# A change to a kernel

A Trainium2 kernel in Tile. Each change is traced through the code before it is run; then its result is given, and at the end why.

## The kernel

This version passes the check below. Parts that the changes do not touch are left out, as marked.

~~~python
from contextlib import ExitStack, contextmanager
import concourse.bass as bass
import concourse.tile as tile
from concourse import mybir
from concourse.masks import make_identity
from concourse._compat import with_exitstack
F32 = mybir.dt.float32
U8 = mybir.dt.uint8
U32 = mybir.dt.uint32
AF = mybir.ActivationFunctionType
ALU = mybir.AluOpType
AX = mybir.AxisListType
PSUM = bass.MemoryType.PSUM
ET = mybir.EngineType
P = 128
D = 256
NB = 2
S = 64
# ... lines 19 to 23 left out
_ROW = [
    ("l0x_bo", 256), ("l0a_ow", 256), ("l0a_ob", 256), ("l1x_bo", 256), ("l1a_b", 32),
    ("l2x_bo", 256), ("l2t_qkvb", 768),
    ("l2t_pb", 256), ("l3x_b2", 256), ("l3f_bg", 8),
# ... lines 28 to 37 stand in the diff
    at, places = 0, {}
    for name, n in columns:
        places[name] = (at, n)
# ... lines 41 to 43 left out
COL, N_COL = _places(_COL)
SMALL, N_SMALL = _places(_SMALL)
@with_exitstack
def tile_perceiver(ctx: ExitStack, tc: tile.TileContext, i: dict, out: bass.AP):
    nc = tc.nc
    const = ctx.enter_context(tc.tile_pool(name="const", bufs=1))
    xpool = ctx.enter_context(tc.tile_pool(name="x", bufs=2))
    tok = ctx.enter_context(tc.tile_pool(name="tok", bufs=2))
    small = ctx.enter_context(tc.tile_pool(name="small", bufs=4))
    wpool = ctx.enter_context(tc.tile_pool(name="w", bufs=1))
    def stage_pool(**given):
        return tc.tile_pool(reuse_waits="tile", **given)
    psum_now = {"split": None, "scope": ctx.enter_context(ExitStack())}
    @contextmanager
    def psum(pairs, singles):
        if psum_now["split"] != (pairs, singles):
            scope = psum_now["scope"]
            scope.close()
            psum_now.update(
                split=(pairs, singles),
                a=scope.enter_context(stage_pool(name="ps_a", bufs=pairs, space=PSUM)),
                b=scope.enter_context(stage_pool(name="ps_b", bufs=singles, space=PSUM)),
            )
        yield
    def bank():
        return psum_now["b"].tile([P, 512], F32, tag="b", name="bank")
    def two_banks():
        return psum_now["a"].tile([P, 1024], F32, tag="a", name="two_banks")
    def stat(n=1, name="stat"):
        return small.tile([P, n], F32, tag=f"s{n}", bufs=12 if n == 1 else 4, name=name)
    turn = [0]
# ... lines 75 to 92 left out
    W_BUFS = {"w8": 6, "w4": 4, "w2": 6}
    def weight(name, index=None):
        src = i[name] if index is None else i[name][index]
        size = 4
        for n in src.shape[1:]:
            size *= n
        tag = "w2" if size <= 2048 else "w4" if size <= 4096 else "w8"
        t = wpool.tile(list(src.shape), F32, tag=tag, bufs=W_BUFS[tag], name=f"{name}_sb")
        nc.sync.dma_start(t, src)
        return t
# ... lines 103 to 110 left out
    l1f_b2 = const.tile([8, D], F32, name="l1f_b2")
    l3f_b2 = const.tile([8, D], F32, name="l3f_b2")
    nc.scalar.dma_start(cols, i["cols"])
    nc.scalar.dma_start(ctx_gb, i["ctx_gb"])
    def row(name):
        at, n = ROW[name]
        return rows[:, at : at + n]
    def col(name, k=0):
        at, _ = COL[name]
        return cols[:, at + k : at + k + 1]
    def router(name, c):
        at, n = SMALL[name]
        return routers[:, c, at : at + n]
    ident = const.tile([P, P], F32, name="ident")
# ... lines 125 to 129 left out
    ones = const.tile([P, P], F32, name="ones")
# ... lines 131 to 135 left out
        channel_multiplier=1,
# ... lines 137 to 139 left out
        channel_multiplier=-1,
# ... lines 141 to 149 left out
    place = const.tile([P, 1], F32, name="place")
    nc.gpsimd.iota(
        place, pattern=[[0, 1]], base=0, channel_multiplier=1,
        allow_small_or_imprecise_dtypes=True,
    )
    bits = const.tile([P, 7], F32, name="bits")
# ... lines 156 to 161 left out
    iota8 = const.tile([P, 8], F32, name="iota8")
    nc.gpsimd.iota(
        iota8, pattern=[[1, 8]], base=0, channel_multiplier=0,
        allow_small_or_imprecise_dtypes=True,
# ... lines 166 to 168 left out
        nc.scalar.activation(junk, behind, func, scale=0.0)
    def rstd_of(var, n=1, then=None, bias=eps, scale=1.0):
        root, r = stat(n, "root"), stat(n, "rstd")
        nc.scalar.activation(root, var, AF.Sqrt, bias=bias, scale=scale)
# ... lines 173 to 176 left out
    def layernorm(src, name="xl", tag="xl", twice=False, then=None):
        st = stat(6, "bn_st")
        nc.vector.bn_stats(st, src)
        mv = stat(2, "bn_mv")
        nc.vector.bn_aggr(mv, st)
        if twice:
            r = rstd_of(mv[:, 1:2], 1, then, eps_twice, 1.0 + LN_EPS)
        else:
            r = rstd_of(mv[:, 1:2], 1, then)
        t = tok.tile([P, D], F32, tag=tag, name=name)
        nc.vector.tensor_scalar(t, src, mv[:, 0:1], r, ALU.subtract, ALU.mult)
        return t
    def transposed(src, n, pool=tok, tag="xT", name="xT"):
        t = pool.tile([P, n, P], F32, tag=tag, name=name)
        for at in range(0, n, 4):
            m = min(4, n - at)
            ps = bank()
            for c in range(m):
                nc.tensor.transpose(
                    ps[:, c * P : (c + 1) * P], src[:, (at + c) * P : (at + c + 1) * P], ident
                )
            evacuate(t[:, at : at + m, :].rearrange("p c t -> p (c t)"), ps[:, : m * P])
        return t
    def accumulate(dst, pairs):
        for k, (lhsT, rhs) in enumerate(pairs):
            nc.tensor.matmul(dst, lhsT, rhs, start=(k == 0), stop=(k == len(pairs) - 1))
    def residual(x, ps, bias=None):
        base = x
        if bias is not None:
            base = tok.tile([P, D], F32, tag="xb", name="x_bias")
            nc.gpsimd.tensor_tensor(base, x, bias, ALU.add)
        new = xpool.tile([P, D], F32, tag="x", name="x_new")
        nc.vector.tensor_tensor(new, ps, base, ALU.add)
        return new
    @contextmanager
    def in_written_order():
        traced = nc.cur_bb.bb.instructions
        first = len(traced)
        last = {}
# ... lines 216 to 232 left out
    def later(work=None):
        if waiting:
            waiting.pop()()
        if work is not None:
            waiting.append(work)
    def gate(xT, name, bias=None):
        ps = bank()
        accumulate(ps[:, :8], [(xT[:, c, :], router(name, c)) for c in range(2)])
        lg = stat(8, "logits")
# ... lines 242 to 245 left out
        best = stat(8, "best")
        nc.vector.max(best, lg)
        diff, th, w = stat(name="g_d"), stat(name="g_t"), stat(2, "top_w")
        nc.vector.tensor_tensor(diff, best[:, 0:1], best[:, 1:2], ALU.subtract)
        nc.scalar.activation(th, diff, AF.Tanh, scale=0.5)
        at = small.tile([P, 8], U32, tag="at", name="at")
        nc.vector.max_index(at, best, lg)
        atf = stat(8, "atf")
        nc.vector.tensor_copy(atf, at)
        nc.vector.tensor_scalar(w[:, 0:1], th, 0.5, 0.5, ALU.mult, ALU.add)
        nc.vector.tensor_scalar(w[:, 1:2], th, -0.5, 0.5, ALU.mult, ALU.add)
        comb, second = stat(8, "comb"), stat(8, "second")
        nc.vector.tensor_scalar(comb, iota8, atf[:, 0:1], w[:, 0:1], ALU.is_equal, ALU.mult)
# ... lines 259 to 272 stand in the diff
        def add(self, hT, w2, e):
            ps = bank()
            accumulate(ps[:, :D], [(hT[:, f, :], w2[:, f, :]) for f in range(w2.shape[1])])
            new = xpool.tile([P, D], F32, tag="x", name="x_new")
            nc.vector.scalar_tensor_tensor(
                new, ps[:, :D], self.comb[:, e : e + 1], self.x, ALU.mult, ALU.add
            )
            self.x = new
    def features(xT, w, at, n):
        ps = bank()
        for f in range(n):
            accumulate(
                ps[:, f * P : (f + 1) * P],
                [(w[:, c, (at + f) * P : (at + f + 1) * P], xT[:, c, :]) for c in range(2)],
            )
        return ps
    half = [slice(64 * n, 64 * n + 64) for n in range(2)]
    def context_values(ps, w, b, t, us=(0, 1)):
# ... lines 291 to 299 left out
    class NarrowKeys:
        def __init__(self, v_pool, bk):
            self.kT = {}
            self.v = v_pool.tile([P, NB, 2, 4, D], F32, name="n_v")
            self.bk = bk
        def room(self, pool, pieces):
            for c, b in pieces:
                self.kT[c, b] = pool.tile([P, 2, 512], F32, name=f"n_kT{c}{b}")
# ... lines 308 to 334 left out
        def evict_keys(self, dst, src, bias):
            evacuate_bias(dst, src, bias)
        def evict_values(self, dst, src):
            evacuate(dst, src)
    class NarrowKeysAhead(NarrowKeys):
        def evict_keys(self, dst, src, bias):
            nc.scalar.activation(dst, src, AF.Identity, bias=bias, scale=1.0)
        def evict_values(self, dst, src):
            nc.scalar.copy(dst, src)
# ... lines 344 to 351 stand in the diff
        xh = pool.tile([P, NB, 2, 4, CD + 1], F32, name="xh")
        cx_dram = i["ctx"].rearrange("p (b n t) d -> p b n t d", b=NB, n=2)
        wv = pool.tile([CH + 1, 2, D], F32, name="l0x_wv")
        m8 = pool.tile([64, NB, 512], U8, name="m8")
        for n in range(2):
            nc.scalar.dma_start(m8[32 * n : 32 * n + 1], i["mask"][n : n + 1])
        wk = weight("l0x_wk")
        wlkv = weight("l0x_wlkv")
        wq = weight("l0x_wq")
# ... lines 361 to 370 left out
        kv1.wv, kv1.wk = weight("l1x_wv"), weight("l1x_wk")
# ... lines 372 to 396 left out
        parts = list(enumerate((slice(0, P), half[0])))
# ... lines 398 to 584 left out
        for part in range(2):
# ... lines 586 to 589 left out
        ps = bank()
# ... lines 591 to 664 left out
        turn_u(d)
        heads_of(d)
        ps = bank()
# ... lines 668 to 674 stand in the diff
        wq, wkv, wo = weight("l0a_wq"), weight("l0a_wkv"), weight("l0a_wo")
        xl = layernorm(x, twice=True, then=AF.Exp)
        xlT = pool.tile([P, 2, P], F32, name="l0a_xT")
# ... lines 678 to 681 left out
        base = tok.tile([P, D], F32, tag="xb", name="x_bias")
        nc.gpsimd.tensor_tensor(base, x, row("l0a_ob"), ALU.add)
        steps(fill[1], 2)
        ps = bank()
# ... lines 686 to 691 left out
        ps = features(xlT, wkv, 0, 1)
        kT = pool.tile([P, P], F32, name="l0a_kT")
        nc.scalar.copy(kT, ps[:, :P])
        ps = features(xlT, wq, 0, 4)
# ... lines 696 to 701 left out
        ps = bank()
# ... lines 703 to 723 left out
        ps = bank()
# ... lines 725 to 733 left out
        ps = bank()
# ... lines 735 to 749 left out
    with psum(2, 4), stage_pool(name="l0f", bufs=2) as pool:
        with in_written_order():
            xl = layernorm(x, then=AF.Gelu)
            steps(fill[3], 1)
            xlT = transposed(xl, 2)
            steps(fill[3])
        mix = Mix(x, gate(xlT, "l0f"))
# ... lines 757 to 766 left out
    def narrow_attention(pool, att, x, wq, bq, bv, kv, gap, tail=()):
# ... lines 768 to 771 left out
        at = COL[bq][0]
# ... lines 773 to 779 left out
        sc, p, total, pT, part = {}, {}, {}, {}, {}
# ... lines 781 to 816 left out
        def turn(u, k):
            t = u % 4
            pT[u, k] = att.tile(
                [P, 4, P], F32, tag=f"pT{t}{k}", bufs=1 if 2 * k + 1 <= t else 2,
                name="pT",
            )
            ps = bank()
            for kc in range(4):
                nc.tensor.transpose(
                    ps[:, kc * P : (kc + 1) * P],
                    p[u][:, (4 * k + kc) * P : (4 * k + kc + 1) * P], ident,
                )
            return ps
# ... lines 830 to 835 left out
        def spread(g):
            rinv = stat(4, "rinv")
            nc.vector.reciprocal(rinv, total[g])
            wide = att.tile([P, 4, 32], F32, tag="wide", bufs=2, name="wide")
            nc.gpsimd.tensor_copy(wide, rinv.unsqueeze(2).to_broadcast([P, 4, 32]))
            return wide
        def weigh(g, k, wide=None):
            b, c, _ = units[4 * g]
# ... lines 844 to 854 left out
        def first_half(g, po):
            part[g] = att.tile([P, 2 * P], F32, tag="part", bufs=2, name="part")
            nc.vector.tensor_copy(part[g], po[:, : 2 * P])
            own = part[g][:, P:]
# ... lines 859 to 861 left out
        def heads_of(g):
            b, c, _ = units[4 * g]
            own = att.tile([P, P], F32, tag="own", bufs=2, name="own")
# ... lines 865 to 869 left out
        with in_written_order():
            steps(gap, 3)
            xlT = transposed(layernorm(x, then=AF.Exp), 2)
# ... lines 873 to 880 left out
            for r in range(rounds):
                g, k = r // 2 - 1, r % 2
                mine, other = 2 * r, 2 * r + 1
                more = r + 1 < rounds
                if g >= 0 and k == 0:
                    wide = spread(g)
# ... lines 887 to 905 left out
                ps = turn(other, 1)
                take(other, 1, ps, nc.vector)
                if g >= 0 and k:
                    heads_of(g)
                if r == rounds - 2:
                    steps(tail, 1)
            g = rounds // 2 - 1
            wide = spread(g)
            first_half(g, weigh(g, 0, wide))
            second_half(g, weigh(g, 1))
            steps(tail, 1)
# ... lines 917 to 923 stand in the diff
        name="l1x_att", bufs=3
    ) as att:
        wq, wo = weight("l1x_wq"), weight("l1x_wo")
        oT = narrow_attention(
            pool, att, x, wq, "l1x_bq", "l1x_bv", kv1, kv1.keys(1, 1), fill[0]
        )
# ... lines 930 to 937 stand in the diff
        ps = bank()
        accumulate(ps[:, :32], [(xlT[:, c, :], router("l1a", c)) for c in range(2)])
        steps(fill[1], 1)
        steps(fill[2], 1)
# ... lines 942 to 950 left out
        nc.vector.tensor_reduce(nm, w, AX.X, ALU.max, negate=True)
        nc.scalar.activation(w, w, AF.Exp, bias=nm, scale=1.0, accum_out=tot)
# ... lines 953 to 955 left out
        width = 32
        for k in range(6):
            src, far = skew[k % 2], 1 << k
            width = min(width + far, S)
# ... lines 960 to 965 left out
            for r, dst in places:
                nc.vector.tensor_scalar(
                    dst, src[r, PAD : PAD + width], unset[r, k : k + 1], None, ALU.mult
                )
                nc.vector.scalar_tensor_tensor(
                    dst, src[r, PAD - far : PAD - far + width], bits[r, k : k + 1], dst,
# ... lines 972 to 974 left out
        ps = bank()
        nc.tensor.matmul(ps[:, :D], bandT[:, 0, :], xl, start=True, stop=True)
# ... lines 977 to 1001 stand in the diff
        wq, wk, wv, wo = (weight(f"l2x_w{n}") for n in "qkvo")
        crows = pool.tile([P, 16, CD], F32, name="l2x_ctx")
        nc.sync.dma_start(crows, i["ctx"])
        with in_written_order():
            last = kv3.values(1, 2)
            steps(last, 2)
            xlT = transposed(layernorm(x, then=AF.Exp), 2)
            steps(last)
        qT = pool.tile([P, 8, P], F32, name="l2x_qT")
        for at in (0, 4):
            ps = features(xlT, wq, at, 4)
# ... lines 1013 to 1019 left out
        for at in (0, 4):
# ... lines 1021 to 1043 left out
        for j in range(8):
            uT = att.tile([CH, 2, 2, NB, S], F32, name="l2x_uT", bufs=2)
            for b in range(NB):
# ... lines 1047 to 1095 left out
                later(finish)
        later()
        last_part()
# ... lines 1099 to 1105 stand in the diff
        kv3.wk = weight("l3x_wk")
        wqkv = weight("l2t_qkv")
        w_gate, w_val = weight("l2t_gate"), weight("l2t_val")
        w_proj, w_projT = weight("l2t_proj"), weight("l2t_projT")
        w_out = weight("l2t_pw")
        LR, NS_STEPS, STEPS = 0.1, 5, 2
# ... lines 1112 to 1114 left out
        nc.gpsimd.tensor_scalar(eye_a, ident, NS_A, 1.0, ALU.mult, ALU.mult)
        def act(tag, name, bufs=1):
# ... lines 1117 to 1156 left out
        with in_written_order():
            fill = [kv3.keys(0, 0), kv3.keys(0, 1)]
            steps(fill[0], 3)
            xlT = transposed(layernorm(x), 2)
# ... lines 1161 to 1177 left out
        ps = bank()
# ... lines 1179 to 1188 left out
        def opened(w, inT, more=(), ps=None, feats=range(8)):
            if ps is None:
                ps = two_banks()
            for f in feats:
                terms = [(w[:, c, f * P : (f + 1) * P], inT[:, c, :]) for c in range(2)]
                terms += [(chunk(rows_, f), e) for rows_, e in more]
                for k, (lhsT, rhs) in enumerate(terms):
                    nc.tensor.matmul(
                        chunk(ps, f), lhsT, rhs, start=(f % 4 == 0 and k == 0), stop=False,
                        skip_group_check=True,
                    )
            return ps
# ... lines 1201 to 1220 left out
        parts = [slice(0, 512), slice(512, 1024)]
        def hidden(a, bps, sig, s, hT, then=None, olds=None):
            b = bps
            for r in parts:
                if olds:
                    nc.vector.tensor_tensor(olds[0][:, r], a[:, r], olds[0][:, r], ALU.add)
                    nc.scalar.activation(sig[:, r], olds[0][:, r], AF.Sigmoid)
                else:
                    nc.scalar.activation(sig[:, r], a[:, r], AF.Sigmoid)
            if then is not None:
                table_for(then, sig[:, 1023:1024])
            if olds:
                for r in parts:
                    nc.vector.tensor_tensor(olds[1][:, r], bps[:, r], olds[1][:, r], ALU.add)
                a, b = olds
            for r in parts:
                nc.vector.tensor_tensor(s[:, r], a[:, r], sig[:, r], ALU.mult)
                nc.vector.tensor_tensor(hT[:, r], b[:, r], s[:, r], ALU.mult)
        def over_features(dst, one, two, n=8):
# ... lines 1240 to 1249 left out
            def __init__(self, name, gram, m, part):
                self.name, self.m = name, m
                self.n = nsp.tile([P, P], F32, tag=f"{name}_n", bufs=1, name="ns_n0")
                nc.scalar.copy(self.n, gram)
                junk = nsp.tile([P, P], F32, tag="j", bufs=1, name="ns_junk")
                nc.vector.scalar_tensor_tensor(
                    junk, gram, 1.0, m, ALU.mult, ALU.mult, accum_out=part
                )
# ... lines 1258 to 1313 left out
        for step in range(STEPS):
# ... lines 1315 to 1356 left out
            part = nsp.tile([P, 3], F32, name="part")
# ... lines 1358 to 1407 left out
        hT = act("h", "h")
        hidden(a, bps, act("sg1", "sig"), act("s", "s"), hT)
        ps = bank()
# ... lines 1411 to 1414 left out
        ps = bank()
        for c in range(2):
            accumulate(
                chunk(ps, c),
                [(w_proj[:, f, c * P : (c + 1) * P], chunk(hT, f)) for f in range(8)]
                + [(chunk(old["y"], c), chunk(cross, k)) for k, old in enumerate(past)],
            )
        oT = pool.tile([P, D], F32, tag="dp0", name="l2t_oT")
        nc.scalar.copy(oT, ps[:, :D])
# ... lines 1424 to 1454 stand in the diff
        ps = features(oT, w1, 0, 4)
        hT = pool.tile([P, 4, P], F32, name="l3x_hT")
        for f in range(4):
            nc.vector.tensor_scalar(
                hT[:, f, :], ps[:, f * P : (f + 1) * P], col("l3x_b1", f), 0.0, ALU.add, ALU.max
            )
# ... lines 1461 to 1468 stand in the diff
        z = pool.tile([P, 2, P], F32, name="l3a_z")
        a = pool.tile([P, 2, P], F32, name="l3a_a")
        u = pool.tile([P, 2, P], F32, name="l3a_u")
        h = pool.tile([P, 2, P], F32, name="l3a_h")
        nbz = stat(2, "l3a_nbz")
# ... lines 1474 to 1476 left out
        for c in range(2):
            nc.scalar.activation(
                z[:, c, :], psz[:, c * P : (c + 1) * P], AF.Sigmoid, bias=col("l3a_bz", c), scale=1.0
            )
            nc.scalar.activation(
                a[:, c, :], psz[:, c * P : (c + 1) * P], AF.Sigmoid, bias=nbz[:, c : c + 1],
                scale=-1.0,
            )
            nc.vector.scalar_tensor_tensor(
                u[:, c, :], psh[:, c * P : (c + 1) * P], col("l3a_bh", c), z[:, c, :],
# ... lines 1487 to 1489 left out
        for c in range(2):
            for b in range(NB):
                r = slice(b * S, (b + 1) * S)
                nc.vector.tensor_tensor_scan(
                    h[:, c, r], a[:, c, r], u[:, c, r], 0.0, ALU.mult, ALU.add
                )
        ps = bank()
# ... lines 1497 to 1527 stand in the diff
    g = {k: np.asarray(v) for k, v in inputs.items()}
    def rows_first(w, p=128):
        *lead, r, n = w.shape
        k = len(lead)
        w = w.reshape(*lead, r // p, p, n)
        return w.transpose(*range(k), k + 1, k, k + 2)
    def column(v):
        return v.reshape(-1, 128).T
    def two_parts(w):
        return np.stack([w[:128], np.concatenate([w[128:], w[128:]])], axis=1)
    def turned(w):
        return np.roll(w.reshape(*w.shape[:-1], -1, 128), 64, axis=-1).reshape(w.shape)
    def both(w):
        parts = [v.reshape(*v.shape[:-1], -1, 128) for v in (w, turned(w))]
        return np.stack(parts, axis=-2).reshape(*w.shape[:-1], -1)
# ... lines 1543 to 1549 left out
    ctx = g["ctx_768"].reshape(2048, 192)
# ... lines 1551 to 1599 left out
    a["l3x_wq"] = rows_first(both(g[p + "Wq"]))
# ... lines 1601 to 1605 left out
    a["l3a_wz"] = rows_first(g[p + "Wz"].T)
    a["l3a_wh"] = rows_first(g[p + "Wh"].T)
    p = "L3_ffn_"
    a["l3f_w0"] = rows_first(g[p + "W0"])
# ... lines 1610 to 1615 stand in the diff
            g["L3_ffn_Wg"], g["L1_attn_W"].T,
        ],
        axis=1,
    ))
    row = {
# ... lines 1621 to 1623 left out
        "l2t_pb": g["L2_attn_proj_b"], "l3x_b2": g["L3_xattn_b2"], "l3f_bg": g["L3_ffn_bg"],
    }
    a["rows"] = np.concatenate([row[name] for name, _ in _ROW])
    by_head = lambda n: np.stack([np.tile(g[f"L2_attn_{m}_{n}"], 8) for m in ("qn", "kn")], axis=1)
    twice = lambda v: np.concatenate([v, v]).reshape(128, 1)
    col = {
        "l0x_lg": column(g["L0_xattn_ln_l_g"]), "l0x_lb": column(g["L0_xattn_ln_l_b"]),
        "l0x_cg": two_parts(g["L0_xattn_ln_x_g"][:, None])[:, :, 0],
        "l0x_cb": two_parts(g["L0_xattn_ln_x_b"][:, None])[:, :, 0],
# ... lines 1633 to 1644 stand in the diff
def kernel(**inputs):
    import concourse.bacc as _bacc
    from concourse.bass_utils import run_bass_kernel_spmd as _run
    nc = _bacc.Bacc("TRN2", target_bir_lowering=False, num_devices=1)
    arrays, args = {}, {}
    for name, a in layout(inputs).items():
        arrays[f"in_{name}_dram"] = a
        args[name] = nc.dram_tensor(
            f"in_{name}_dram", a.shape, mybir.dt.from_np(a.dtype), kind="ExternalInput"
        ).ap()
    out = nc.dram_tensor("out_0_dram", (128, 256), F32, kind="ExternalOutput").ap()
# ... lines 1656 to 1659 left out
~~~

## The check

Each version is built for the chip and then run in the instruction-level simulator with its race detector on. The run must end, and the outputs must be finite and agree with the reference within bounds. A version can fail by a data race, a semaphore race, a deadlock, NaN or inf, wrong values, a read of memory that it has not written, or a refusal by the build. The simulator fills memory that was never written with NaN and refuses most reads of bytes that still belong to an earlier tile. Tile gives a tile its slot at its first write; tiles of one tag take their slots in the order in which the code first writes them, while other ready work may be reordered; a deadlock over slots is found when the kernel is built.

## Change 1, to the kernel above

~~~diff
--- before.py
+++ after.py
@@ -28,10 +28,9 @@
 ]
 _COL = [
     ("l0x_lg", 2), ("l0x_lb", 2), ("l0x_cg", 2), ("l0x_cb", 2), ("l0x_qg", 1), ("l0x_kg", 1), ("l0a_w", 2), ("l0a_b", 2),
-    ("l1x_bq", 4), ("l1x_bk", 4), ("l1x_bv", 2), ("l1f_b1", 64),
+    ("l1x_bq", 4), ("l1x_bk", 4), ("l1x_bv", 2),
     ("l3x_bq", 4), ("l3x_bk", 4), ("l3x_bv", 2), ("l3x_b1", 4), ("l3a_bz", 2), ("l3a_bh", 2),
     ("l2t_scale", 2), ("l2t_bias", 2),
-    ("l3f_b0", 64), ("l3f_b1", 64),
 ]
 _SMALL = [("l0f", 8), ("l1f", 8), ("l2f", 8), ("l3f", 8), ("l1a", 32)]
 def _places(columns):
@@ -259,14 +258,6 @@
         nc.vector.tensor_scalar(second, iota8, atf[:, 1:2], w[:, 1:2], ALU.is_equal, ALU.mult)
         nc.vector.tensor_tensor(comb, comb, second, ALU.add)
         return comb
-    def expert_bias(x, comb, b2):
-        ps = bank()
-        nc.tensor.transpose(ps[0:8, :P], comb, ident)
-        cT = tok.tile([8, P], F32, tag="cT", name="cT")
-        nc.vector.tensor_copy(cT, ps[0:8, :P])
-        ps = bank()
-        nc.tensor.matmul(ps[:, :D], cT, b2, start=True, stop=True)
-        return residual(x, ps[:, :D])
     class Mix:
         def __init__(self, x, comb):
             self.x, self.comb = x, comb
@@ -344,8 +335,310 @@
     def steps(work, n=9):
         for _, _ in zip(range(n), work):
             pass
-    ahead = ExitStack()
-    kv1 = NarrowKeysAhead(ahead.enter_context(stage_pool(name="l1x_v", bufs=1)), "l1x_bk")
+    SLOTS, OVER = 64, 4
+    class Counting:
+        def __init__(self, pool, biases=None):
+            def made(n, name):
+                return pool.tile([P, n], F32, name=name)
+            self.count = made(P, "count1")
+            nc.gpsimd.iota(
+                self.count, pattern=[[1, P]], base=1, channel_multiplier=0,
+                allow_small_or_imprecise_dtypes=True,
+            )
+            self.upto = made(P, "upto")
+            nc.gpsimd.affine_select(
+                out=self.upto, in_=ones, pattern=[[1, P]], compare_op=ALU.is_ge, fill=0.0,
+                base=0, channel_multiplier=-1,
+            )
+            self.p = made(1, "pcol")
+            nc.gpsimd.iota(
+                self.p, pattern=[[0, 1]], base=0, channel_multiplier=1,
+                allow_small_or_imprecise_dtypes=True,
+            )
+            if biases is None:
+                return
+            self.p32 = made(1, "pmod")
+            for k, src in ((5, self.p), (6, self.p32)):
+                nc.vector.scalar_tensor_tensor(
+                    self.p32, bits[:, k : k + 1], -float(1 << k), src, ALU.mult, ALU.add
+                )
+            self.own = pool.tile([P, 8, SLOTS], F32, name="own_e")
+            nc.vector.tensor_scalar(
+                self.own.rearrange("p e s -> p s e"),
+                iota8.unsqueeze(1).to_broadcast([P, SLOTS, 8]), self.p32, None, ALU.is_equal,
+            )
+            self.biases = made(512, "bs")
+            nc.sync.dma_start(self.biases, i[biases])
+    class Shelf:
+        def __init__(self, name, order, place, more=None):
+            self.name, self.order, self.place, self.more = name, order, place, more
+            self.at = {}
+        def room(self, tag, n):
+            if tag == "more":
+                return self.more.tile([P, n], F32, name="more_w")
+            return wpool.tile([P, n], F32, tag=tag, bufs=W_BUFS[tag], name=f"{self.name}_w_sb")
+        def whole(self, t, wide):
+            return lambda c, f: t[:, c * wide + f.start : c * wide + f.stop]
+        def load(self, r):
+            for n in self.order:
+                src = i[f"{self.name}_w{n}"]
+                _, _, chunks, wide = src.shape
+                for j in range(2):
+                    t = self.room(self.place(r, j, n), chunks * wide)
+                    nc.sync.dma_start(t, src[2 * r + j].rearrange("p c f -> p (c f)"))
+                    self.at[r, j, n] = self.whole(t, wide)
+        def fetch(self, blocks, index, index2):
+            for j, n in blocks:
+                src = i[f"{self.name}_w{n}"]
+                _, _, chunks, wide = src.shape
+                tag = self.place(OVER, j, n)
+                parts = 2 if tag == "halves" else 1
+                ts = []
+                for k in range(parts):
+                    size = chunks * wide // parts
+                    t = self.room(tag if parts == 1 else "w4" if size > 512 else "w2", size)
+                    if size == 512:
+                        nc.gpsimd.memset(t, 0.0)
+                    at = index[:, j : j + 1] if parts == 1 else index2[:, j, k : k + 1]
+                    nc.gpsimd.indirect_dma_start(
+                        t, None, src.rearrange("e p (k c) f -> (e p k) (c f)", k=parts),
+                        bass.IndirectOffsetOnAxis(ap=at, axis=0),
+                        bounds_check=8 * P * parts - 1, oob_is_err=False,
+                    )
+                    ts.append(self.whole(t, wide))
+                each = chunks // parts
+                self.at[OVER, j, n] = lambda c, f, ts=ts, each=each: ts[c // each](c % each, f)
+    def experts(name, kind, x, consts, shelf, blocks, pool, acc, bias=None, b2=None, fill=()):
+        count = consts.count
+        table = AF.Gelu if kind == "gelu" else AF.Silu
+        width = 512 if kind == "gated" else 1024
+        from_slot = pool.tile([P, OVER + 1, P], F32, name="from_slot")
+        over, over_w = (pool.tile([P, P], F32, name=n) for n in ("over", "over_w"))
+        own_over = pool.tile([P, P], F32, name="own_over")
+        to_slot = pool.tile([P, 8, SLOTS], F32, name="to_slot")
+        slot_w = pool.tile([P, 8, SLOTS], F32, name="slot_w")
+        xg, hT, y = {}, {}, {}
+        def columns(r):
+            n = 4 if r == OVER else 2
+            return [slice(k * P // n, (k + 1) * P // n) for k in range(n)]
+        def opened(r):
+            ps = two_banks()
+            low, high = slice(0, 512), slice(512, 1024)
+            if kind == "both":
+                other = two_banks()
+                parts = [
+                    (ps[:, low], 1, low, 0), (other[:, low], 0, low, 2),
+                    (ps[:, high], 1, high, 1), (other[:, high], 0, high, 3),
+                ]
+            else:
+                parts = [(ps[:, low], 1, low, 0), (ps[:, high], 1, high, 1)]
+            if kind != "gated":
+                mine = own_over if r == OVER else consts.own[:, 2 * r : 2 * r + 2].rearrange(
+                    "p e s -> p (e s)"
+                )
+                for part, _, _, k in parts:
+                    e = slice(32 * k, 32 * k + 8)
+                    nc.tensor.matmul(
+                        part, mine[e], consts.biases[e], start=True, stop=False,
+                        skip_group_check=True,
+                    )
+            return parts
+        def hidden(r, parts):
+            prod = pool.tile([P, width], F32, name="m_prod", bufs=2)
+            g = None if kind == "gelu" else pool.tile([P, width], F32, name="m_g")
+            for k, (part, n, f, _) in enumerate(parts):
+                for c in range(2):
+                    for j, s in enumerate(columns(r)):
+                        nc.tensor.matmul(
+                            part[s], xg[r][:, c, s], shelf.at[r, j, n](c, f),
+                            start=(kind == "gated" and c == 0), stop=(c == 1),
+                            skip_group_check=True,
+                        )
+                if kind == "gelu":
+                    nc.scalar.activation(prod[:, f], part, AF.Gelu)
+                elif k % 2 == 0:
+                    nc.scalar.activation(g[:, f], part, AF.Silu)
+                else:
+                    f = parts[k - 1][2]
+                    nc.vector.tensor_tensor(prod[:, f], part, g[:, f], ALU.mult)
+            hT[r] = pool.tile([P, width // P, P], F32, name="m_hT", bufs=2)
+            return prod
+        def gather(r):
+            ps = bank()
+            pick = over if r == OVER else to_slot[:, 2 * r : 2 * r + 2].rearrange("p e s -> p (e s)")
+            for c in range(2):
+                nc.tensor.matmul(
+                    ps[:, c * P : (c + 1) * P], xl[:, c * P : (c + 1) * P], pick,
+                    start=True, stop=True,
+                )
+            if r == OVER:
+                nc.tensor.transpose(ps[:, 2 * P : 3 * P], over_w, ident)
+            xg[r] = pool.tile([P, 2, P], F32, name="m_xg", bufs=2)
+            nc.scalar.copy(xg[r].rearrange("p c s -> p (c s)"), ps[:, : 2 * P])
+            if r == OVER:
+                nc.vector.tensor_copy(from_slot[:, OVER], ps[:, 2 * P : 3 * P])
+        def turn(r, prod, k):
+            ps = bank()
+            for f in range(4):
+                nc.tensor.transpose(
+                    ps[:, f * P : (f + 1) * P], prod[:, (4 * k + f) * P : (4 * k + f + 1) * P],
+                    ident,
+                )
+            dst = hT[r][:, 4 * k : 4 * k + 4].rearrange("p f s -> p (f s)")
+            if k or kind == "gated":
+                nc.vector.tensor_copy(dst, ps)
+            else:
+                nc.scalar.copy(dst, ps)
+        def out_of(r):
+            ps = bank()
+            last = width // P - 1
+            for f in range(last + 1):
+                for j, s in enumerate(columns(r)):
+                    nc.tensor.matmul(
+                        ps[s, :D], hT[r][:, f, s], shelf.at[r, j, 2](f, slice(0, D)),
+                        start=(f == 0), stop=(f == last),
+                    )
+            y[r] = pool.tile([P, D], F32, name="m_y", bufs=2)
+            nc.scalar.copy(y[r], ps[:, :D])
+        def scatter(r):
+            nc.tensor.matmul(
+                acc, from_slot[:, r], y[r], start=(b2 is None and r == 0), stop=(r == OVER),
+                skip_group_check=True,
+            )
+        steps(fill, 1)
+        xl = layernorm(x, then=table)
+        xlT = transposed(xl, 2)
+        ps = bank()
+        accumulate(ps[:, :8], [(xlT[:, c, :], router(name, c)) for c in range(2)])
+        sums = opened(0)
+        steps(fill, 1)
+        lg, best = stat(8, "logits"), stat(8, "best")
+        if bias is None:
+            nc.vector.tensor_copy(lg, ps[:, :8])
+        else:
+            nc.vector.tensor_tensor(lg, ps[:, :8], bias, ALU.add)
+        nc.vector.max(best, lg)
+        at = small.tile([P, 8], U32, tag="at", name="at")
+        nc.vector.max_index(at, best, lg)
+        atf = stat(8, "atf")
+        nc.vector.tensor_copy(atf, at)
+        first, second, mask = (pool.tile([P, 8], F32, name=f"m_m{k}") for k in range(3))
+        nc.vector.tensor_scalar(first, iota8, atf[:, 0:1], None, ALU.is_equal)
+        nc.vector.scalar_tensor_tensor(mask, iota8, atf[:, 1:2], first, ALU.is_equal, ALU.add)
+        diff, th, w = stat(name="g_d"), stat(name="g_t"), stat(2, "top_w")
+        nc.vector.tensor_tensor(diff, best[:, 0:1], best[:, 1:2], ALU.subtract)
+        nc.scalar.activation(th, diff, AF.Tanh, scale=0.5)
+        ps = bank()
+        nc.tensor.matmul(ps[:, :8], consts.upto, mask, start=True, stop=True)
+        nc.tensor.matmul(ps[:, 8:16], ones, mask, start=True, stop=True)
+        steps(fill, 1)
+        pos, number = (pool.tile([P, 8], F32, name=n) for n in ("m_pos", "m_number"))
+        nc.vector.tensor_tensor(pos, ps[:, :8], mask, ALU.mult)
+        def slots_of(es):
+            n = es.stop - es.start
+            nc.vector.tensor_tensor(
+                to_slot[:, es], count[:, :SLOTS].unsqueeze(1).to_broadcast([P, n, SLOTS]),
+                pos[:, es].unsqueeze(2).to_broadcast([P, n, SLOTS]), ALU.is_equal,
+            )
+        slots_of(slice(0, 2))
+        nc.scalar.copy(number, ps[:, 8:16])
+        gather(0)
+        steps(fill)
+        slots_of(slice(2, 8))
+        nc.vector.tensor_scalar(w[:, 0:1], th, 0.5, 0.5, ALU.mult, ALU.add)
+        nc.vector.tensor_scalar(w[:, 1:2], th, -0.5, 0.5, ALU.mult, ALU.add)
+        nc.vector.tensor_scalar(second, iota8, atf[:, 1:2], None, ALU.is_equal)
+        comb = stat(8, "comb")
+        nc.vector.tensor_scalar(comb, first, w[:, 0:1], None, ALU.mult)
+        nc.vector.scalar_tensor_tensor(comb, second, w[:, 1:2], comb, ALU.mult, ALU.add)
+        nc.gpsimd.tensor_tensor(
+            slot_w, to_slot, comb.unsqueeze(2).to_broadcast([P, 8, SLOTS]), ALU.mult
+        )
+        def plan_blocks():
+            mine, upto_e, off = (pool.tile([P, 8], F32, name=f"m_n{k}") for k in range(3))
+            nc.vector.tensor_scalar(mine, number, SLOTS + 32.0, None, ALU.is_gt)
+            nc.vector.scalar_tensor_tensor(
+                mine, number, float(SLOTS), mine, ALU.is_gt, ALU.add
+            )
+            nc.vector.tensor_tensor_scan(upto_e, ones[:, :8], mine, 0.0, ALU.mult, ALU.add)
+            ends = pool.tile([P, 4, 8], F32, name="m_ends")
+            expert = stat(4, "expert")
+            nc.vector.tensor_tensor(
+                ends, upto_e.unsqueeze(1).to_broadcast([P, 4, 8]),
+                count[:, :4].unsqueeze(2).to_broadcast([P, 4, 8]), ALU.is_lt,
+            )
+            nc.vector.tensor_reduce(expert, ends, AX.X, ALU.add)
+            index = small.tile([P, 4], U32, tag="index", bufs=1, name="index")
+            nc.vector.tensor_scalar(index, expert, float(P), consts.p, ALU.mult, ALU.add)
+            row_at = stat(4, "row_at")
+            nc.vector.tensor_scalar(row_at, expert, float(P), consts.p, ALU.mult, ALU.add)
+            index2 = small.tile([P, 4, 2], U32, tag="index2", bufs=1, name="index2")
+            for k in range(2):
+                nc.vector.tensor_scalar(
+                    index2[:, :, k], row_at, 2.0, float(k), ALU.mult, ALU.add
+                )
+            shelf.fetch(blocks, index, index2)
+            if kind != "gated":
+                nc.vector.tensor_scalar(
+                    own_over.rearrange("p (k s) -> p k s", k=4),
+                    expert.unsqueeze(2).to_broadcast([P, 4, 32]), consts.p32, None, ALU.is_equal,
+                )
+            nc.vector.tensor_tensor(off, upto_e, mine, ALU.subtract)
+            nc.vector.tensor_scalar(off, off, 32.0, -float(SLOTS), ALU.mult, ALU.add)
+            nc.vector.tensor_tensor(off, off, pos, ALU.add)
+            nc.vector.scalar_tensor_tensor(off, pos, float(SLOTS), off, ALU.is_gt, ALU.mult)
+            place_over = stat(2, "place_over")
+            for k, m in enumerate((first, second)):
+                nc.vector.scalar_tensor_tensor(
+                    mine, m, 1.0, off, ALU.mult, ALU.mult, accum_out=place_over[:, k : k + 1]
+                )
+            one_w = pool.tile([P, P], F32, name="one_w")
+            nc.vector.tensor_scalar(over, count, place_over[:, 0:1], None, ALU.is_equal)
+            nc.vector.tensor_scalar(over_w, over, w[:, 0:1], None, ALU.mult)
+            nc.vector.tensor_scalar(
+                one_w, count, place_over[:, 1:2], w[:, 1:2], ALU.is_equal, ALU.mult
+            )
+            nc.vector.scalar_tensor_tensor(
+                over, count, place_over[:, 1:2], over, ALU.is_equal, ALU.add
+            )
+            nc.vector.tensor_tensor(over_w, over_w, one_w, ALU.add)
+        def ways_back():
+            ps = bank()
+            for k in range(4):
+                nc.tensor.transpose(
+                    ps[:, k * P : (k + 1) * P],
+                    slot_w[:, 2 * k : 2 * k + 2].rearrange("p e s -> p (e s)"), ident,
+                )
+            nc.scalar.copy(from_slot[:, :4].rearrange("p r s -> p (r s)"), ps)
+            if b2 is not None:
+                ps = bank()
+                nc.tensor.transpose(ps[0:8, :P], comb, ident)
+                cT = tok.tile([8, P], F32, tag="cT", name="cT")
+                nc.scalar.copy(cT, ps[0:8, :P])
+                nc.tensor.matmul(acc, cT, b2, start=True, stop=False, skip_group_check=True)
+        for r in range(OVER + 1):
+            prod = hidden(r, sums if r == 0 else opened(r))
+            if r == 0:
+                shelf.load(2)
+                shelf.load(3)
+            if kind != "gated":
+                turn(r, prod, 0)
+            if r:
+                out_of(r - 1)
+            if r < OVER:
+                gather(r + 1)
+            turn(r, prod, 0 if kind == "gated" else 1)
+            if r == 0:
+                plan_blocks()
+            if r == 1:
+                ways_back()
+            if r:
+                scatter(r - 1)
+        out_of(OVER)
+        scatter(OVER)
+        return residual(x, acc)
+    ahead1 = ExitStack()
+    kv1 = NarrowKeysAhead(ahead1.enter_context(stage_pool(name="l1x_v", bufs=1)), "l1x_bk")
     with psum(2, 4), stage_pool(name="l0x", bufs=1) as pool, stage_pool(
         name="l0x_prep", bufs=2
     ) as prep, in_written_order():
@@ -668,7 +961,7 @@
         accumulate(ps[:, :D], [(oT[:, c, :], wo[:, c, :]) for c in range(2)])
         x = residual(x, ps[:, :D], row("l0x_bo"))
     pieces = [(c, b) for b in range(NB) for c in range(2)]
-    kv1.room(ahead.enter_context(stage_pool(name="l1x_k", bufs=1)), pieces)
+    kv1.room(ahead1.enter_context(stage_pool(name="l1x_k", bufs=1)), pieces)
     fill = [kv1.keys(0, 0), kv1.keys(0, 1), kv1.keys(1, 0), kv1.values(1, 2)]
     steps(fill[0], 3)
     with psum(2, 4), stage_pool(name="l0a", bufs=1) as pool, in_written_order():
@@ -917,7 +1210,10 @@
             heads_of(g)
             steps(tail)
         return oT
-    kv3 = NarrowKeysAhead(ctx.enter_context(stage_pool(name="l3x_v", bufs=1, side="right")), "l3x_bk")
+    ahead = ExitStack()
+    kv3 = NarrowKeysAhead(
+        ahead.enter_context(stage_pool(name="l3x_v", bufs=1, side="right")), "l3x_bk"
+    )
     kv3.wv = weight("l3x_wv")
     fill = [kv3.values(0, 0), kv3.values(0, 2), kv3.values(1, 0)]
     with psum(3, 2), stage_pool(name="l1x", bufs=1) as pool, stage_pool(
@@ -930,8 +1226,19 @@
         ps = bank()
         accumulate(ps[:, :D], [(oT[:, c, :], wo[:, c, :]) for c in range(2)])
         x = residual(x, ps[:, :D], row("l1x_bo"))
-    ahead.close()
-    with psum(2, 4), stage_pool(name="l1a", bufs=1) as pool, in_written_order():
+    ahead1.close()
+    def place1(r, j, n):
+        if r == OVER:
+            return "more" if n == 1 else "w8"
+        return "more" if (r, n) in ((1, 2), (2, 1)) else "w8"
+    beside = ExitStack()
+    shelf = Shelf(
+        "l1f", (1, 2), place1, beside.enter_context(stage_pool(name="l1f_more", bufs=4))
+    )
+    shelf.load(0)
+    shelf.load(1)
+    consts = Counting(beside.enter_context(stage_pool(name="l1f_const", bufs=1)), "l1f_bs")
+    with psum(2, 3), stage_pool(name="l1a", bufs=1) as pool, in_written_order():
         steps(fill[1], 1)
         xl = layernorm(x, then=AF.Exp)
         xlT = transposed(xl, 2)
@@ -977,25 +1284,15 @@
         steps(fill[2], 1)
         x = residual(x, ps[:, :D])
         steps(fill[2])
-    with psum(2, 4), stage_pool(name="l1f", bufs=2) as pool:
-        xlT = transposed(layernorm(x, then=AF.Gelu), 2)
-        mix = Mix(x, gate(xlT, "l1f"))
-        for e in range(8):
-            w1 = weight("l1f_w1", e)
-            w2 = weight("l1f_w2", e)
-            hT = pool.tile([P, 8, P], F32, name="l1f_hT")
-            for at in (0, 4):
-                ps = features(xlT, w1, at, 4)
-                for f in range(4):
-                    nc.scalar.activation(
-                        hT[:, at + f, :], ps[:, f * P : (f + 1) * P], AF.Gelu,
-                        bias=col("l1f_b1", e * 8 + at + f), scale=1.0,
-                    )
-            if e == 0:
-                mix.x = expert_bias(mix.x, mix.comb, l1f_b2)
-            later(lambda hT=hT, w2=w2, e=e: mix.add(hT, w2, e))
-        later()
-        x = mix.x
+    with psum(2, 3), stage_pool(name="l1f", bufs=1) as pool, stage_pool(
+        name="ps_acc", bufs=1, space=PSUM
+    ) as acc_pool, in_written_order():
+        x = experts(
+            "l1f", "gelu", x, consts, shelf,
+            [(j, n) for n in (1, 2) for j in range(4)],
+            pool, acc_pool.tile([P, D], F32, name="acc"), b2=l1f_b2,
+        )
+    beside.close()
     with psum(2, 4), stage_pool(name="l2x", bufs=1) as pool, stage_pool(
         name="l2x_att", bufs=3
     ) as att:
@@ -1099,7 +1396,7 @@
         ps = bank()
         accumulate(ps[:, :D], [(oT[:, k, :], wo[:, k, :]) for k in range(8)])
         x = residual(x, ps[:, :D], row("l2x_bo"))
-    kv3.room(ctx.enter_context(stage_pool(name="l3x_k", bufs=1)), [(0, 0), (1, 0)])
+    kv3.room(ahead.enter_context(stage_pool(name="l3x_k", bufs=1)), [(0, 0), (1, 0)])
     with psum(2, 4), stage_pool(name="l2t", bufs=1) as pool, stage_pool(
         name="l2t_ns", bufs=2
     ) as nsp:
@@ -1424,31 +1721,40 @@
         ps = bank()
         accumulate(ps[:, :D], [(chunk(oT, c), w_out[:, c, :]) for c in range(2)])
         x = residual(x, ps[:, :D], row("l2t_pb"))
-    kv3.room(ctx.enter_context(stage_pool(name="l3x_k2", bufs=1)), [(0, 1), (1, 1)])
-    with psum(2, 4), stage_pool(name="l2f", bufs=2) as pool:
+    kv3.room(ahead.enter_context(stage_pool(name="l3x_k2", bufs=1)), [(0, 1), (1, 1)])
+    def place2(r, j, n):
+        if n == 1:
+            return "w8"
+        return "halves" if r == OVER and j >= 2 else "w4"
+    with psum(2, 3), stage_pool(name="l2f", bufs=1) as pool, stage_pool(
+        name="ps_acc", bufs=1, space=PSUM
+    ) as acc_pool:
+        shelf = Shelf("l2f", (1, 2), place2)
+        shelf.load(0)
+        shelf.load(1)
+        consts = Counting(pool)
         with in_written_order():
             last = kv3.keys(1, 0)
-            steps(last, 3)
-            xlT = transposed(layernorm(x, then=AF.Silu), 2)
-            steps(last)
-        mix = Mix(x, gate(xlT, "l2f"))
-        for e in range(8):
-            w1 = weight("l2f_w1", e)
-            w2 = weight("l2f_w2", e)
-            psg = features(xlT, w1, 0, 4)
-            psu = features(xlT, w1, 4, 4)
-            g = pool.tile([P, 512], F32, name="l2f_g")
-            nc.scalar.activation(g, psg, AF.Silu)
-            hT = pool.tile([P, 4, P], F32, name="l2f_hT")
-            nc.vector.tensor_tensor(hT.rearrange("p f t -> p (f t)"), psu, g, ALU.mult)
-            later(lambda hT=hT, w2=w2, e=e: mix.add(hT, w2, e))
-        later()
-        x = mix.x
+            steps(last, 2)
+            x = experts(
+                "l2f", "gated", x, consts, shelf,
+                [(j, n) for n in (1, 2) for j in range(4)],
+                pool, acc_pool.tile([P, D], F32, name="acc"), fill=last,
+            )
     with psum(3, 2), stage_pool(name="l3x", bufs=1) as pool, stage_pool(
         name="l3x_att", bufs=3
     ) as att:
         wq = weight("l3x_wq")
         w1, w2 = weight("l3x_w1"), weight("l3x_w2")
+        wz, wh = weight("l3a_wz"), weight("l3a_wh")
+        def place3(r, j, n):
+            if r < OVER:
+                return "more" if r % 2 else "w8"
+            if n == 0:
+                return "halves" if j < 2 else "more"
+            return "w8" if n == 1 or j < 2 else "more"
+        shelf = Shelf("l3f", (1, 0, 2), place3)
+        shelf.load(0)
         oT = narrow_attention(
             pool, att, x, wq, "l3x_bq", "l3x_bv", kv3, kv3.keys(1, 1)
         )
@@ -1461,8 +1767,11 @@
         ps = bank()
         accumulate(ps[:, :D], [(hT[:, f, :], w2[:, f, :]) for f in range(4)])
         x = residual(x, ps[:, :D], row("l3x_b2"))
-    with psum(2, 4), stage_pool(name="l3a", bufs=1) as pool:
-        wz, wh = weight("l3a_wz"), weight("l3a_wh")
+    ahead.close()
+    shelf.more = ctx.enter_context(stage_pool(name="l3f_more", bufs=6))
+    shelf.load(1)
+    consts = Counting(ctx.enter_context(stage_pool(name="l3f_const", bufs=1)), "l3f_bs")
+    with psum(2, 3), stage_pool(name="l3a", bufs=1) as pool:
         xlT = transposed(layernorm(x, then=AF.Sigmoid), 2)
         psz = features(xlT, wz, 0, 2)
         psh = features(xlT, wh, 0, 2)
@@ -1497,31 +1806,15 @@
         for c in range(2):
             nc.tensor.transpose(ps[:, c * P : (c + 1) * P], h[:, c, :], ident)
         x = residual(x, ps[:, :D])
-    with psum(2, 4), stage_pool(name="l3f", bufs=2) as pool:
-        xlT = transposed(layernorm(x, then=AF.Silu), 2)
-        mix = Mix(x, gate(xlT, "l3f", row("l3f_bg")))
-        for e in range(8):
-            w0, w1, w2 = weight("l3f_w0", e), weight("l3f_w1", e), weight("l3f_w2", e)
-            hT = pool.tile([P, 8, P], F32, name="l3f_hT")
-            g = pool.tile([P, 8, P], F32, name="l3f_g")
-            for at in (0, 4):
-                psh = features(xlT, w0, at, 4)
-                psg = features(xlT, w1, at, 4)
-                for f in range(4):
-                    k = e * 8 + at + f
-                    nc.scalar.activation(
-                        g[:, at + f, :], psg[:, f * P : (f + 1) * P], AF.Silu,
-                        bias=col("l3f_b1", k), scale=1.0,
-                    )
-                    nc.vector.scalar_tensor_tensor(
-                        hT[:, at + f, :], psh[:, f * P : (f + 1) * P], col("l3f_b0", k),
-                        g[:, at + f, :], ALU.add, ALU.mult,
-                    )
-            if e == 0:
-                mix.x = expert_bias(mix.x, mix.comb, l3f_b2)
-            later(lambda hT=hT, w2=w2, e=e: mix.add(hT, w2, e))
-        later()
-        x = mix.x
+    with psum(2, 3), stage_pool(name="l3f", bufs=1) as pool, stage_pool(
+        name="ps_acc", bufs=1, space=PSUM
+    ) as acc_pool, in_written_order():
+        x = experts(
+            "l3f", "both", x, consts, shelf,
+            [(j, 1) for j in range(4)] + [(j, 0) for j in range(4)]
+            + [(j, 2) for j in (2, 3, 0, 1)],
+            pool, acc_pool.tile([P, D], F32, name="acc"), row("l3f_bg"), l3f_b2,
+        )
     nc.sync.dma_start(out, x)
 def layout(inputs):
     import numpy as np
@@ -1610,6 +1903,12 @@
     a["l3f_w1"] = rows_first(g[p + "W1"])
     a["l3f_w2"] = rows_first(g[p + "W2"])
     a["l3f_b2"] = g[p + "b2"]
+    for level, names in (("l1f", ("L1_ffn_b1",)), ("l3f", (p + "b1", p + "b0"))):
+        bs = a[level + "_bs"] = np.zeros((128, 512), np.float32)
+        for k, name in enumerate(names):
+            for h in range(2):
+                at = 32 * (2 * k + h)
+                bs[at : at + 8] = g[name].reshape(8, 2, 512)[:, h]
     a["routers"] = rows_first(np.concatenate(
         [
             g["L0_ffn_router_w"].T, g["L1_ffn_gate_w"], g["L2_ffn_router_w"].T,
@@ -1633,12 +1932,11 @@
         "l0x_qg": twice(g["L0_xattn_qn_g"]), "l0x_kg": twice(g["L0_xattn_kn_g"]),
         "l0a_w": column(g["L0_attn_norm_w"]), "l0a_b": column(g["L0_attn_norm_b"]),
         "l1x_bq": column(both(g["L1_xattn_bq"])), "l1x_bk": column(both(g["L1_xattn_bk"])),
-        "l1x_bv": column(g["L1_xattn_bv"]), "l1f_b1": column(g["L1_ffn_b1"]),
+        "l1x_bv": column(g["L1_xattn_bv"]),
         "l3x_bq": column(both(g["L3_xattn_bq"])), "l3x_bk": column(both(g["L3_xattn_bk"])),
         "l3x_bv": column(g["L3_xattn_bv"]), "l3x_b1": column(g["L3_xattn_b1"]),
         "l3a_bz": column(g["L3_attn_bz"]), "l3a_bh": column(g["L3_attn_bh"]),
         "l2t_scale": by_head("scale"), "l2t_bias": by_head("bias"),
-        "l3f_b0": column(g["L3_ffn_b0"]), "l3f_b1": column(g["L3_ffn_b1"]),
     }
     a["cols"] = np.concatenate([col[name] for name, _ in _COL], axis=1)
     return {k: np.ascontiguousarray(v) for k, v in a.items()}
~~~

### Trace

1. Hunks in order.
- `_COL` drops `l1f_b1`, `l3f_b0`, `l3f_b1`. `expert_bias` goes.
- New `Counting`, `Shelf` (tags `w8`, `w4`, `w2`, pool `more`, indirect DMA) and `experts` (rounds 0..4, PSUM tags `a`, `b`, tile `acc`). `ahead` becomes `ahead1` for `kv1`.
- The `kv3` pools move from `ctx` to a new `ahead`.
- l1a, l1f, l2f, l3a and l3f use `psum(2, 3)`; the three expert stages add `ps_acc`.
- `wz`, `wh` load earlier; `l3f_more` has 6 slots.
- `layout` builds `l1f_bs`, `l3f_bs`.

2. PSUM count: 2 pairs × 2 + 3 + 1 = 8 banks of 8. For kind "both", `opened(0)` holds both `a` slots until `hidden(0)`, and everything between uses `bank()`. The filler `kv3.keys` in l2f is left out; there `opened` writes nothing, so it takes no slot early.

3. Slots in l1f. Weights are 2×1024 or 8×256 floats, 8192 B.
- `w8` order: r0 (4 tiles), r1 n1 (2), r2 n2 (2), r3 (4), overflow n2 (4).
- r2 n2 needs r0 n1, read in `hidden(0)`, traced before `shelf.load(2)`. r3 n1 needs r1 n1, freed by `hidden(1)`. r3 n2 needs r0 n2, freed by `out_of(0)`.
- The first reader of any r3 tile is `hidden(3)`, after those.
- `more` (4): r1 n2, r2 n1, then overflow n1 waits for `out_of(1)` and `hidden(2)`. Overflow n2 waits for `out_of(2)`, `hidden(3)`, `out_of(3)`, and is read in `out_of(OVER)`. No cycle among these.

4. Can a waiting GpSimd fetch block needed GpSimd work? `slot_w` is traced before the round loop, and the next GpSimd work, in `residual`, has `bias=None`. The blocked fetches wait on PE, ScalarE and VectorE work of rounds 1..3, which needs only `slot_w` from GpSimd. The sync loads that wait (r2, r3) come in the order their slots free.

5. Slots in l2f. w1 is 8192 B (`w8`), w2 is 4×256 = 4096 B (`w4`, 4 slots).
- `w4`: r0, r1, then r2 after `out_of(0)`, r3 after `out_of(1)`, overflow j0, j1 after `out_of(2)`.
- Halves: 1024 // 2 = 512, tag `w2`, 4 of 6 slots.
- `w8`: r0..r2 fill six, r3 follows `hidden(0)`, the overflow four follow `hidden(1)` and `hidden(2)`.

6. Slots in l3f.
- r0 takes all six `w8` slots while l3x runs. `wq` (2×512), `w1` (2×512) and `w2` (4×256) are 4096 B each, tag `w4`: 3 of 4. `wz`, `wh` are 2048 B, tag `w2`. None competes for `w8`.
- r1 and r3 use `more` (6), r2 uses `w8`.
- Overflow: n1 takes four `w8` slots freed by `hidden(2)`. n0 j0, j1 take four `w4` halves of 1024 floats. n0 j2, j3 and n2 j2, j3 take `more` slots freed by `hidden(3)`. n2 j0, j1 take `w8` after `out_of(2)`. `hidden(4)` follows `hidden(3)`, so the chain resolves.

7. Written-bits. The Trainium skill, page "PSUM — Partial Sum Buffer", states that a first matmul clears the bits of the bank on the quadrants it writes, and that different quadrants are independent.
- Gated: `part[s]` is a partition slice (64 or 32 rows) with `start` at c = 0 for each s. Each clears only its own quadrants.
- Other kinds: the bias matmul opens all 128 × 512, and the rest add.
- `gather` and the two count matmuls are complete groups; a later `start` clears bits, not data.
- `acc` is opened by `cT` in `ways_back` (r = 1) before `scatter(0)`, or by `scatter(0)` when `b2 is None`.
- Bias matmuls with k = 0..3 use different row tiles and write four different banks, so the row-tile collision does not arise.

8. Routing numbers. `upto[p, i]` is 1 for i ≥ p, so `pos` is the 1-based rank. An expert holds at most 128 tokens, so at most 2 blocks of 32. Can blocks exceed 4? Counts sum to 256. Three overflowing experts with 5 blocks need 97+97+65 = 259 > 256; at most three experts can exceed 64. Four suffice. `index2` = 2·(e·128+p)+k matches `(e p k)`. `p32` is p mod 32, assuming `bits[:, k]` holds bit k; those lines are left out. The bias layout `at = 32 * (2 * k + h)` gives b1 low, b1 high, b0 low, b0 high, while `parts` pairs k = 0 with n1 low, 2 with n0 low, 1 with n1 high, 3 with n0 high. These agree.

9. Unused blocks. With total blocks T, `expert[k]` counts experts with `upto_e < k+1`. For k ≥ T it is 8, so `index` is 1024..1151, above `bounds_check` 1023; `index2` is at least 2048, above 2047. With `oob_is_err=False` no error is raised and no source row exists. T = 4 needs counts like 97+97 or 97+65+65 of 256, against a mean of 32. Unused blocks are the expected case. What the fetch leaves in the destination, the Trainium skill does not say; the code's own `memset` before a fetch treats it as unwritten.

10. Who wrote those bytes before the read? `memset` runs only `if size == 512`, that is the `w2` halves of l2f. The first overflow tile is l1f (j0, n1): `self.more.tile([P, 2048])`, with no `memset`. Its slot was last filled by the load of r1 n2 or r2 n1, under an earlier tile. `hidden(4)` reads it as `shelf.at[4, j, 1](c, f)` for every j, without a condition. If the skipped rows stay unwritten for the new tile, this is a read of an earlier tile's bytes, which the simulator refuses.

11. The numbers alone would survive. For an unused block `over` columns are 0, so `xg` is 0; `own_over` compares 8 with `p32` on rows 0..7 and gives 0; 0 × finite stale weights is 0. Every `more`, `w8` slot was fully loaded with finite weights before. Only `w2` slots may hold narrower earlier tiles, it seems, which would explain the single `memset`. So NaN or wrong values are unlikely, and the outcome turns on ownership: whether the skipped fetch counts as a write of the whole destination pattern is not shown by any printed line.

12. Pool order. `ahead` holds `l3x_v` (right side), `l3x_k`, `l3x_k2`, closed after l3x with inner stage pools already shut. `beside` opens after `ahead1.close()` and closes after l1f.

13. SBUF. `wpool` is 48+16+12 = 76 KiB. l3f adds `more` 48 KiB, constants about 5 KiB, and a stage pool of about 32 KiB (from_slot 2.5, four P-wide tiles 2, slots 4, prod 8, g 4, hT 8, xg 2, y 2): about 161 KiB of about 208. The `const`, `tok` sizes are partly left out, so the total cannot be formed. l2f holds both key pools (16 KiB) and 16 KiB of values without `more`.

14. Operands. Output slices at partitions 0/32/64/96 and lhsT/rhs at `32*k` match the tile-position rule in the Trainium skill, page "TensorE: Matmul & The Clock Gate". `mine[e]` and `biases[e]` start on the same partition. Each VectorE instruction has at most one PSUM input. `slot_w` on GpSimd is SBUF only.

15. Weighing. Slots, banks, bits and indices close on printed lines. Space is open but not shown to fail. The one followed fault is steps 9 and 10: out-of-range fetches into reused slots with no `memset`, read in round 4 of l1f on every schedule whenever fewer than four blocks are used. It rests on the skipped rows remaining the earlier tile's bytes; if the fetch counts as a full write, the version likely passes. The forecast is a refused read of stale weights in `hidden(4)` of l1f.

Verdict before the run: it reads memory that it has not written, or goes out of bounds (chance of passing: 42 in 100).

### Result

The version passed the check. It also gave the right result on a Trainium2 chip.

## Why change 1 passed

A near version produced NaN or inf:

~~~text
NonfiniteError: l2f_w_sb_4432 has 16384 nan elements, 50%
~~~

From that version to this one:

~~~diff
--- before.py
+++ after.py
@@ -398,4 +398,6 @@
                     size = chunks * wide // parts
                     t = self.room(tag if parts == 1 else "w4" if size > 512 else "w2", size)
+                    if size == 512:
+                        nc.gpsimd.memset(t, 0.0)
                     at = index[:, j : j + 1] if parts == 1 else index2[:, j, k : k + 1]
                     nc.gpsimd.indirect_dma_start(
~~~

The exposed place is `Shelf.fetch`. For an unused overflow block `expert` is 8, so `index` is 1024..1151 against `bounds_check` 1023, and `index2` starts at 2048 against 2047. With `oob_is_err=False` the rows are skipped, yet `hidden` and `out_of` read every block.

The deciding rule comes from the two runs. A skipped fetch raises no refusal of the read, but the slot keeps its old bytes. The code multiplies these by zeros, since the block's `over` columns are 0, so they must be finite. The `more` and `w8` slots, and the `w4` slots that l2f uses, were filled whole by `Shelf.load` (2048, 2048 and 1024 floats per partition). One `w4` slot may stay with `kv3.wk` through l2f; its shape is not printed. The `w2` slots get no such load, and `if size == 512: nc.gpsimd.memset(t, 0.0)` covers exactly those: the four l2f halves of 1024 // 2 floats for `j >= 2`.

Without it the message names `l2f_w_sb_4432`. 16384 at 50% is 32768 = 128 × 256 elements, likely one `slice(0, D)` of such a half, read in `out_of(OVER)`. Which earlier `w2` tile left bytes unwritten lies partly in omitted lines. The version without the `memset` on a chip: not run.

The trace in hindsight. Step 10 went wrong: "If the skipped rows stay unwritten for the new tile, this is a read of an earlier tile's bytes". Step 15 turned that condition into the forecast without a test. For those tiles `indirect_dma_start(t, ...)` is the only write and names all of `t`; Tile gives a slot at the first write, so the fetch is what claims it. The narrow guard `size == 512` also fits a concern over NaN content, not over ownership. Step 11 had the real cause ("Only `w2` slots may hold narrower earlier tiles") but was ranked lower; its "Only" is too wide, since by the tag rule `w4` slots can hold narrower tiles too: l2f's loads fill those that l2f uses, and `kv3.wk` may keep the other. The near version got through l1f, unrefused, before failing in l2f.

Step 3 overcounts: four overflow n2 tiles need two pairs freed, by `out_of(2)` and `hidden(3)`, not `out_of(3)`. Steps 5 and 6 leave out `kv3.wk = weight("l3x_wk")`, loaded in l2t ahead of `kv3.keys(1, 0)` in l2f and `kv3.keys(1, 1)` in l3x. Its shape and its readers are not printed, so the free-slot counts there (four `w4` slots in l2f, "4 of 6", "3 of 4") are not established.

To carry over. Where an indirect DMA with `oob_is_err=False` may skip rows of a tile that a matmul then multiplies by zeros, check for each pool tag that every byte of the slot was earlier filled with finite values or is cleared first. In these runs the skipped rows showed up as NaN content, not as a refused read.
